# A change to a kernel

A Trainium2 kernel in Tile for eight cores. Each change is traced through the code before it is run; then its result is given, and at the end why.

## The inputs

From the reference program:

~~~python
kernel_name = 'mk_prb_d1_jaxref_r8_b80a78'
~~~

The reference program's inputs, by name, type and shape, before any split over the cores:

~~~text
L0_attn_x: bfloat16 [2, 2048, 128]
L0_attn_W_spin: bfloat16 [128, 128]
L0_attn_b_spin: bfloat16 [128]
L0_attn_W_global: bfloat16 [128, 128]
L0_attn_W_J: bfloat16 [128, 128]
L0_attn_beta: bfloat16 [1]
L0_ffn_Wg: bfloat16 [16, 128]
L0_ffn_bg: bfloat16 [16]
L0_ffn_Wgu: bfloat16 [16, 128, 256]
L0_ffn_bgu: bfloat16 [16, 256]
L0_ffn_Wd: bfloat16 [16, 128, 128]
L0_ffn_bd: bfloat16 [16, 128]
~~~

## The kernel

This version passes the check below. Lines that stand in the diff are not repeated here, as marked.

~~~python
import numpy as np
import ml_dtypes
from concourse import mybir, bass
from concourse.libnrt import logical_to_physical_core_id, PhysicalAddress, get_dma_mask_from_physical
A = mybir.ActivationFunctionType
ALU = mybir.AluOpType
AX = mybir.AxisListType
ET = mybir.EngineType
BF = mybir.dt.bfloat16
F16 = mybir.dt.float16
F32 = mybir.dt.float32
I32 = mybir.dt.int32
U32 = mybir.dt.uint32
U16 = mybir.dt.uint16
def input_shard_spec():
    return {"L0_attn_x": ("core_a", ("core_b", "hbm"), None)}
def consts():
    p = np.arange(128)
    cb = np.zeros((128, 528), np.float32)
    cb[:, 0:128] = np.eye(128)
    cb[:, 128:256] = (p[:, None] < p[None, :])
    cb[:, 256:384] = np.eye(128) - 1.0 / 128
    cb[0:16, 384:400] = np.eye(16)
    cb[16, 384:400] = 1.0
    cb[:, 400:528] = np.tile(64.0 * np.arange(16), 8)[None, :]
    ch = np.zeros((128, 352), np.float32)
    ch[:, 0:128] = (p[:, None] % 16 == p[None, :] % 16)
    ch[:, 128:136] = (p[:, None] // 16 == np.arange(8)[None, :])
    ch[:, 136:152] = np.arange(16)[None, :]
    ch[:, 152:216] = 16.0 * np.arange(64)[None, :]
    ch[:, 216:224] = p[:, None] + 128.0 * np.array([0, 0, 1, 1, 0, 0, 1, 1])[None, :]
    ch[0:16, 224:352] = (np.arange(16)[:, None] == p[None, :] % 16)
    return cb.astype(ml_dtypes.bfloat16), ch.astype(np.float16)
def phys(logical, node4):
    return logical_to_physical_core_id(logical, node4, trn_type="TRN2")
def kernel(tc, ins, outs):
    nc = tc.nc
    x = ins["L0_attn_x"][0]
    out = outs[0]
    cbn, chn = consts()
    cb_d = nc.inline_tensor(cbn, name="cb_d")
    ch_d = nc.inline_tensor(chn, name="ch_d")
    with tc.sbuf_pool(name="sb", bufs=1) as sb, tc.psum_pool(name="ps", bufs=1) as ps:
        def T(shape, dt, name):
            return sb.tile(shape, dt, name=name)
        def PS(shape, dt, tag, bufs, name):
            return ps.tile(shape, dt, name=name, tag=tag, bufs=bufs)
        def M(shape, dt, name):
            return PS(shape, dt, "M", 3, name)
        every = T([128, 2, 8, 256], BF, "every")
        KR = T([128, 3, 512], BF, "KR")
        V = T([128, 4, 512], BF, "V")
        V4 = V[:].rearrange("p s (c h) -> p s c h", c=4)
        xo = T([128, 4, 128], BF, "xo")
        cb = T([128, 528], BF, "cb")
        ch = T([128, 352], F16, "ch")
        ws = T([128, 128], BF, "ws")
        wj = T([128, 128], BF, "wj")
        wgl = T([128, 128], BF, "wgl")
        wgt = T([16, 128], BF, "wgt")
        bcol = T([128, 1], BF, "bcol")
        beta = T([128, 1], BF, "beta")
        bg = T([128, 16], BF, "bg")
        bgu = T([17, 256], BF, "bgu")
# ... lines 65 to 86 stand in the diff
        eh = cb[0:17, 384:400]
        e64 = cb[0:1, 400:528]
        sel = ch[:, 0:128]
        maskc = ch[:, 128:136]
        iota16 = ch[:, 136:152]
# ... lines 92 to 97 stand in the diff
        nc.vector.memset(eps[:], 1e-5)
        nc.scalar.preload_act_table_set("natural_log_exp_and_others")
        dispi = T([128, 130], U16, "dispi")
# ... lines 101 to 393 stand in the diff
~~~

## The check

Each version is built for the chip and then run in the instruction-level simulator with its race detector on. The run must end, and the outputs must be finite and agree with the reference within bounds. A version can fail by a data race, a semaphore race, a deadlock, NaN or inf, wrong values, a read of memory that it has not written, or a refusal by the build. The simulator fills memory that was never written with NaN and refuses most reads of bytes that still belong to an earlier tile. Tile gives a tile its slot at its first write; tiles of one tag take their slots in the order in which the code first writes them, while other ready work may be reordered; a deadlock over slots is found when the kernel is built.

## Change 1, to the kernel above

~~~diff
--- before.py
+++ after.py
@@ -65,22 +65,19 @@
         bd = T([16, 128], BF, "bd")
         Wgu = T([128, 16, 256], BF, "Wgu")
         Wd = T([128, 16, 128], BF, "Wd")
+        Wgu_v = ins["L0_ffn_Wgu"].rearrange("e h f -> h e f")
+        Wd_v = ins["L0_ffn_Wd"].rearrange("e f h -> f e h")
         nc.sync.dma_start(out=xo[:], in_=x.rearrange("(p c) h -> p c h", p=128))
-        nc.sync.dma_start(out=cb[:], in_=cb_d[:, :])
         nc.sync.dma_start(out=wj[:], in_=ins["L0_attn_W_J"][:, :])
         nc.sync.dma_start(out=ws[:], in_=ins["L0_attn_W_spin"][:, :])
+        nc.sync.dma_start(out=cb[:], in_=cb_d[:, :])
         nc.sync.dma_start(out=wgt[:], in_=ins["L0_ffn_Wg"][:, :])
         nc.sync.dma_start(out=bcol[:], in_=ins["L0_attn_b_spin"][:].rearrange("(p o) -> p o", o=1))
         nc.sync.dma_start(out=bg[:], in_=ins["L0_ffn_bg"][:].rearrange("(o e) -> o e", o=1).broadcast_to([128, 16]))
         nc.sync.dma_start(out=ch[:], in_=ch_d[:, :])
-        nc.sync.dma_start(out=Wgu[:], in_=ins["L0_ffn_Wgu"].rearrange("e h f -> h e f"))
         nc.gpsimd.memset(bgu[:], 1.0)
         nc.gpsimd.memset(bgu[:, 0::2], 0.0)
         nc.sync.dma_start(out=bgu[0:16, :], in_=ins["L0_ffn_bgu"][:, :])
-        nc.sync.dma_start(out=Wd[:], in_=ins["L0_ffn_Wd"].rearrange("e f h -> f e h"))
-        nc.sync.dma_start(out=wgl[:], in_=ins["L0_attn_W_global"][:, :])
-        nc.sync.dma_start(out=bd[:], in_=ins["L0_ffn_bd"][:, :])
-        nc.sync.dma_start(out=beta[:], in_=ins["L0_attn_beta"][:].rearrange("(o e) -> o e", o=1).broadcast_to([128, 1]))
         ident = cb[:, 0:128]
         Ut = cb[:, 128:256]
         Cm = cb[:, 256:384]
@@ -92,6 +89,8 @@
         iota16a = ch[:, 152:216]
         tok = ch[:, 216:224]
         rep = ch[0:16, 224:352]
+        warm = T([128, 512], BF, "warm")
+        nc.vector.memset(warm[:], 0.0)
         ones = T([128, 128], BF, "ones")
         nc.vector.memset(ones[:], 1.0)
         eps = T([128, 1], F32, "eps")
@@ -101,293 +100,398 @@
         nc.gpsimd.memset(dispi[:, 128:130], 0)
         combi = T([128, 66], U16, "combi")
         nc.gpsimd.memset(combi[:, 64:66], 0)
-        with tc.collective(replica_groups=[list(range(8))], shared_outs=[every[:], KR[:], V[:]], sems=4) as cc:
-            sem_k, sem_v, sem_a, sem_b = cc.sems
-            bst = T([128, 4, 6], F32, "bst")
-            mv = T([128, 4, 2], F32, "mv")
+        tasks = []
+        def at(t, fn, *a):
+            tasks.append((t, len(tasks), fn, a))
+        D = {}
+        bst = T([128, 4, 6], F32, "bst")
+        mv = T([128, 4, 2], F32, "mv")
+        lo = T([128, 4], F32, "lo")
+        ro = T([128, 4], F32, "ro")
+        xnT = T([128, 512], BF, "xnT")
+        xoT = T([128, 512], BF, "xoT")
+        def warmup(n):
+            w = PS([128, 512], F32, "S", 2, "w")
+            for _ in range(n):
+                nc.tensor.matmul(w[:], warm[:, 0:128], warm[:], start=True, stop=True)
+        def ln_stats():
             for b in range(4):
                 nc.vector.bn_stats(bst[:, b, :], xo[:, b, :])
             for b in range(4):
                 nc.vector.bn_aggr(mv[:, b, :], bst[:, b, :])
-            lo = T([128, 4], F32, "lo")
-            ro = T([128, 4], F32, "ro")
             nc.scalar.activation(lo[:], mv[:, :, 1], A.Ln, bias=eps[:, 0:1])
             nc.scalar.activation(ro[:], lo[:], A.Exp, scale=-0.5)
+            nc.scalar.preload_act_table_set("exp_and_others")
+        def ln_apply():
             for b in range(4):
                 nc.vector.tensor_scalar(V4[:, 0, b, :], xo[:, b, :], mv[:, b, 0:1], ro[:, b:b + 1], ALU.subtract, ALU.mult)
             pt2 = M([128, 512], BF, "pt2")
             for b in range(4):
                 nc.tensor.transpose(pt2[:, b * 128:(b + 1) * 128], V4[:, 0, b, :], ident)
-            xnT = T([128, 512], BF, "xnT")
-            nc.vector.tensor_copy(xnT[:], pt2[:])
+            D["pt2"] = pt2
+        def ln_out():
+            nc.vector.tensor_copy(xnT[:], D["pt2"][:])
             nc.vector.memset(V4[:, 0, :, 0], 1.0)
+        def exchange():
             for arm in tc.SwitchCoreId([ET.Pool], n=256):
                 lgc = arm.logical
                 rk = lgc % 8
                 me = int(arm) % 128
-                for (dst, src, sm) in ((KR, xnT, sem_k), (V, V, sem_v)):
+                for (dst, src, sm) in ((KR, xnT, D["sem_k"]), (V, V, D["sem_v"])):
                     for d in range(1, 4):
                         peer = phys(lgc - rk + (rk // 4) * 4 + (rk + d) % 4, arm.node_id_4)
                         pa_ = PhysicalAddress.from_phys(peer, node_id=arm.node_id_4)
                         o = dst[:, 3 - d, :] if dst is KR else dst[:, 4 - d, :]
                         i = src[:] if dst is KR else src[:, 0, :]
-                        cc.remote_dma(o, i, remote_sem=sm, pid=pa_.pnc, routing_id=pa_.rid,
-                                      dma_engine_mask=get_dma_mask_from_physical(me, peer))
-            cc.wait_inc(sem_k, 48, acquire=[KR[:]])
-            cc.wait_inc(sem_v, 48, acquire=[V[:, 1:4, :]])
+                        D["cc"].remote_dma(o, i, remote_sem=sm, pid=pa_.pnc, routing_id=pa_.rid,
+                                           dma_engine_mask=get_dma_mask_from_physical(me, peer))
+            D["cc"].wait_inc(D["sem_k"], 48, acquire=[KR[:]])
+            D["cc"].wait_inc(D["sem_v"], 48, acquire=[V[:, 1:4, :]])
+            for (o, i) in ((Wgu[:, 0:8, :], Wgu_v[:, 0:8, :]), (Wd[:, 0:8, :], Wd_v[:, 0:8, :]),
+                           (Wgu[:, 8:16, :], Wgu_v[:, 8:16, :]), (Wd[:, 8:16, :], Wd_v[:, 8:16, :])):
+                w = nc.sync.dma_start(out=o, in_=i)
+                tc.add_manual_dep(w.ins, D["vready"].ins.name) if False else None
+            nc.sync.dma_start(out=wgl[:], in_=ins["L0_attn_W_global"][:, :])
+            nc.sync.dma_start(out=bd[:], in_=ins["L0_ffn_bd"][:, :])
+            nc.sync.dma_start(out=beta[:], in_=ins["L0_attn_beta"][:].rearrange("(o e) -> o e", o=1).broadcast_to([128, 1]))
+        at(-1.0, warmup, 6)
+        at(1.1, ln_stats)
+        at(2.9, ln_apply)
+        at(4.0, ln_out)
+        at(4.3, exchange)
+        T1 = T([128, 128], BF, "T1")
+        MT = T([128, 128], BF, "MT")
+        cq = T([128, 1], F32, "cq")
+        wgh = T([128, 16], BF, "wgh")
+        wgo = T([128, 16], BF, "wgo")
+        def prep_q1():
             pw = PS([128, 128], F32, "G", 1, "pw")
             nc.tensor.matmul(pw[:], wj[:], ws[:], start=True, stop=True)
             t10 = T([128, 1], F32, "t10")
-            nc.vector.tensor_copy(t10[:], pw[:, 0:1])
-            T1 = T([128, 128], BF, "T1")
-            nc.vector.tensor_scalar(T1[:], pw[:], t10[:, 0:1], None, ALU.subtract)
+            nc.scalar.mul(t10[:], pw[:, 0:1], -1.0)
+            nc.scalar.activation(T1[:], pw[:], A.Identity, bias=t10[:, 0:1])
+        def prep_q2():
             pw2 = PS([128, 129], F32, "U", 1, "pw2")
             nc.tensor.matmul(pw2[:, 0:128], ws[:], T1[:], start=True, stop=True)
             nc.tensor.matmul(pw2[:, 128:129], T1[:], bcol[:], start=True, stop=True)
-            MT = T([128, 128], BF, "MT")
             nc.scalar.copy(MT[:], pw2[:, 0:128])
-            cq = T([128, 1], F32, "cq")
             nc.scalar.copy(cq[:], pw2[:, 128:129])
+        def raw_T():
             pt = M([128, 512], BF, "pt")
             for b in range(4):
                 nc.tensor.transpose(pt[:, b * 128:(b + 1) * 128], xo[:, b, :], ident)
-            xoT = T([128, 512], BF, "xoT")
-            nc.scalar.copy(xoT[:], pt[:])
+            D["pt"] = pt
+        def raw_out():
+            nc.vector.tensor_copy(xoT[:], D["pt"][:])
+        def prep_g1():
             pgw = PS([128, 16], BF, "G", 1, "pgw")
             nc.tensor.transpose(pgw[:], wgt[:], ident[0:16, 0:16])
             wgT = T([128, 16], BF, "wgT")
             nc.scalar.copy(wgT[:], pgw[:])
             pgc = PS([128, 16], F32, "G", 1, "pgc")
             nc.tensor.matmul(pgc[:], Cm, wgT[:], start=True, stop=True)
-            wgh = T([128, 16], BF, "wgh")
             nc.scalar.copy(wgh[:], pgc[:])
-            wgo = T([128, 16], BF, "wgo")
-            nc.vector.tensor_tensor(wgo[:], pgc[:], wgh[:], op=ALU.subtract)
+            D["pgc"] = pgc
+        def prep_g2():
+            nc.vector.tensor_tensor(wgo[:], D["pgc"][:], wgh[:], op=ALU.subtract)
+        at(1.9, prep_q1)
+        at(2.5, raw_T)
+        at(2.7, prep_q2)
+        at(2.75, prep_g1)
+        at(2.85, raw_out)
+        at(3.3, prep_g2)
+        QT = T([128, 512], BF, "QT")
+        def queries():
+            pq = PS([128, 512], F32, "U", 1, "pq")
+            nc.tensor.matmul(pq[:], MT[:], xnT[:], start=True, stop=True)
+            nc.scalar.activation(QT[:, 0:256], pq[:, 0:256], A.Identity, bias=cq[:, 0:1])
+            nc.scalar.activation(QT[:, 256:512], pq[:, 256:512], A.Identity, bias=cq[:, 0:1])
+        at(4.2, queries)
+        O = PS([128, 512], F32, "O", 1, "O")
+        def keys(c):
+            if c < 4:
+                return xnT[:, c * 128:(c + 1) * 128]
+            return KR[:, c // 4 - 1, (c % 4) * 128:(c % 4 + 1) * 128]
+        def score(hf, u):
+            S = PS([128, 2, 256], F32, "S", 2, "S")
+            for i in range(2):
+                nc.tensor.matmul(S[:, i, :], keys(2 * u + i), QT[:, 256 * hf:256 * hf + 256], start=True, stop=True)
+            e = sb.tile([128, 2, 256], BF, name="e", tag="e", bufs=6)
+            nc.scalar.activation(e[:], S[:], A.Exp, scale=float(1.0 / np.sqrt(128.0)))
+            D["e", hf, u] = e
+        def accum(hf, u):
+            e = D["e", hf, u]
+            for i in range(2):
+                c = 2 * u + i
+                nc.tensor.matmul(O[:, 256 * hf:256 * hf + 256], V4[:, c // 4, c % 4, :], e[:, i, :],
+                                 start=(hf == 0 and c == 0), stop=(c == 15), skip_group_check=True)
+        lg = T([128, 4, 16], F32, "lg")
+        lg2 = T([128, 4, 16], F32, "lg2")
+        m8 = T([128, 4, 8], F32, "m8")
+        i8 = T([128, 4, 8], U32, "i8")
+        oh = T([128, 8, 16], BF, "oh")
+        ohf = oh[:].rearrange("p g e -> p (g e)")
+        oh4 = oh[:].rearrange("p (f g) e -> p f g e", f=2)
+        sl = T([128, 8], I32, "sl")
+        wk = T([128, 4, 2], BF, "wk")
+        wh = T([128, 4, 2], BF, "wh")
+        xg = [T([128, 516], BF, f"xg{q}") for q in range(4)]
+        def logits():
             pl = M([128, 4, 16], F32, "pl")
             for b in range(4):
                 nc.tensor.matmul(pl[:, b, :], xoT[:, b * 128:(b + 1) * 128], wgh[:], start=True, stop=False)
                 nc.tensor.matmul(pl[:, b, :], xoT[:, b * 128:(b + 1) * 128], wgo[:], start=False, stop=True)
-            pq = PS([128, 512], F32, "U", 1, "pq")
-            nc.tensor.matmul(pq[:], MT[:], xnT[:], start=True, stop=True)
-            QT = T([128, 512], BF, "QT")
-            nc.vector.tensor_scalar(QT[:, 0:256], pq[:, 0:256], cq[:, 0:1], None, ALU.add)
-            nc.scalar.activation(QT[:, 256:512], pq[:, 256:512], A.Identity, bias=cq[:, 0:1])
-            O = PS([128, 512], F32, "O", 1, "O")
-            def keys(c):
-                if c < 4:
-                    return xnT[:, c * 128:(c + 1) * 128]
-                return KR[:, c // 4 - 1, (c % 4) * 128:(c % 4 + 1) * 128]
-            def score(hf, u):
-                S = PS([128, 2, 256], F32, "S", 2, "S")
-                for i in range(2):
-                    nc.tensor.matmul(S[:, i, :], keys(2 * u + i), QT[:, 256 * hf:256 * hf + 256], start=True, stop=True)
-                e = sb.tile([128, 2, 256], BF, name="e", tag="e", bufs=6)
-                nc.scalar.activation(e[:], S[:], A.Exp, scale=float(1.0 / np.sqrt(128.0)))
-                return e
-            def accum(hf, u, e):
-                for i in range(2):
-                    c = 2 * u + i
-                    nc.tensor.matmul(O[:, 256 * hf:256 * hf + 256], V4[:, c // 4, c % 4, :], e[:, i, :],
-                                     start=(hf == 0 and c == 0), stop=(c == 15), skip_group_check=True)
-            own = [score(hf, u) for hf in range(2) for u in range(2)]
-            lg = T([128, 4, 16], F32, "lg")
-            nc.vector.tensor_tensor(lg[:], pl[:], ro[:].rearrange("p (b o) -> p b o", o=1).broadcast_to([128, 4, 16]), op=ALU.mult)
-            lg2 = T([128, 4, 16], F32, "lg2")
+            D["pl"] = pl
+        def top2():
+            nc.vector.tensor_tensor(lg[:], D["pl"][:], ro[:].rearrange("p (b o) -> p b o", o=1).broadcast_to([128, 4, 16]), op=ALU.mult)
             nc.vector.tensor_tensor(lg2[:], lg[:], bg[:].rearrange("p (o e) -> p o e", o=1).broadcast_to([128, 4, 16]), op=ALU.add)
-            m8 = T([128, 4, 8], F32, "m8")
-            i8 = T([128, 4, 8], U32, "i8")
             for b in range(4):
                 nc.vector.max(m8[:, b, :], lg2[:, b, :])
             for b in range(4):
                 nc.vector.max_index(i8[:, b, :], m8[:, b, :], lg2[:, b, :])
-            oh = T([128, 8, 16], BF, "oh")
             nc.vector.tensor_tensor(oh[:].rearrange("p (b k) e -> p b k e", k=2),
                                     iota16.rearrange("p (a c e) -> p a c e", a=1, c=1).broadcast_to([128, 4, 2, 16]),
                                     i8[:, :, 0:2].rearrange("p b (k o) -> p b k o", o=1).broadcast_to([128, 4, 2, 16]), op=ALU.is_equal)
-            ohf = oh[:].rearrange("p g e -> p (g e)")
-            oh4 = oh[:].rearrange("p (f g) e -> p f g e", f=2)
-            pp = M([128, 164], F32, "pp")
-            pp4 = pp[:, 0:128].rearrange("p (f g e) -> p f g e", f=2, g=4)
-            cnt = pp[:, 128:160].rearrange("p (f e) -> p f e", f=2)
-            nc.tensor.matmul(pp[:, 0:128], ones[0:1, :], e64, start=True, stop=False)
+        def positions():
+            pp = M([128, 128], F32, "pp")
+            pp4 = pp[:].rearrange("p (f g e) -> p f g e", f=2, g=4)
+            nc.tensor.matmul(pp[:], ones[0:1, :], e64, start=True, stop=False)
             for g in range(3):
                 nc.tensor.matmul(pp4[:, :, g + 1:4, :], ones[:], oh4[:, :, g:g + 1, :].broadcast_to([128, 2, 3 - g, 16]),
                                  start=False, stop=False)
-            nc.tensor.matmul(pp[:, 0:128], Ut, ohf, start=False, stop=True)
+            nc.tensor.matmul(pp[:], Ut, ohf, start=False, stop=True)
             so = T([128, 8, 16], F32, "so")
-            nc.vector.tensor_tensor(so[:], pp[:, 0:128].rearrange("p (g e) -> p g e", g=8), oh[:], op=ALU.mult)
-            sl = T([128, 8], F32, "sl")
-            nc.vector.tensor_reduce(sl[:], so[:], AX.X, ALU.add)
-            sli = T([128, 8], I32, "sli")
-            nc.vector.tensor_copy(sli[:], sl[:])
+            nc.vector.tensor_tensor(so[:], pp[:].rearrange("p (g e) -> p g e", g=8), oh[:], op=ALU.mult)
+            with nc.allow_low_precision("integers"):
+                nc.vector.tensor_reduce(sl[:], so[:], AX.X, ALU.add)
             sbi = T([128, 8], I32, "sbi")
-            nc.vector.tensor_single_scalar(sbi[:], sli[:], 15, ALU.bitwise_and)
+            nc.vector.tensor_single_scalar(sbi[:], sl[:], 15, ALU.bitwise_and)
             sai = T([128, 8], I32, "sai")
-            nc.vector.tensor_single_scalar(sai[:], sli[:], 4080, ALU.bitwise_and)
+            nc.vector.tensor_single_scalar(sai[:], sl[:], 4080, ALU.bitwise_and)
             Bo = T([128, 8, 16], F16, "Bo")
             nc.vector.tensor_tensor(Bo[:], iota16.rearrange("p (o e) -> p o e", o=1).broadcast_to([128, 8, 16]),
                                     sbi[:].rearrange("p (g o) -> p g o", o=1).broadcast_to([128, 8, 16]), op=ALU.is_equal)
             Bt = T([128, 8, 16], F16, "Bt")
+            Ao = T([128, 8, 64], F16, "Ao")
+            pi = M([16, 128], F32, "pi")
             nc.vector.tensor_tensor(Bt[:], Bo[:], tok.rearrange("p (g o) -> p g o", o=1).broadcast_to([128, 8, 16]), op=ALU.mult)
-            Ao = T([128, 8, 64], F16, "Ao")
-            nc.vector.tensor_tensor(Ao[:], iota16a.rearrange("p (o e) -> p o e", o=1).broadcast_to([128, 8, 64]),
-                                    sai[:].rearrange("p (g o) -> p g o", o=1).broadcast_to([128, 8, 64]), op=ALU.is_equal)
-            pi = M([16, 128], F32, "pi")
             for hf in range(2):
+                g4 = slice(4 * hf, 4 * hf + 4)
+                nc.vector.tensor_tensor(Ao[:, g4, :], iota16a.rearrange("p (o e) -> p o e", o=1).broadcast_to([128, 4, 64]),
+                                        sai[:, g4].rearrange("p (g o) -> p g o", o=1).broadcast_to([128, 4, 64]), op=ALU.is_equal)
                 for g in range(4):
                     nc.tensor.matmul(pi[:, 64 * hf:64 * hf + 64], Bt[:, 4 * hf + g, :], Ao[:, 4 * hf + g, :], start=(g == 0), stop=(g == 3))
+            D["pi"] = pi
+        def dispatch():
             pis = T([16, 128], F16, "pis")
-            nc.vector.tensor_copy(pis[:], pi[:])
+            nc.vector.tensor_copy(pis[:], D["pi"][:])
             pr = M([128, 128], F32, "pr")
             nc.tensor.matmul(pr[:], rep, pis[:], start=True, stop=True)
             nc.vector.tensor_scalar(dispi[:, 0:128], pr[:], 255.0, None, ALU.min)
+            for q in range(4):
+                nc.gpsimd.indirect_copy(xg[q][:], xnT[:, 256 * (q // 2):256 * (q // 2) + 256], dispi[:, 32 * q:32 * q + 33], True)
+        def combine_idx():
             cr = T([128, 8, 8], F16, "cr")
             nc.vector.tensor_tensor(cr[:], maskc.rearrange("p (o e) -> p o e", o=1).broadcast_to([128, 8, 8]),
                                     sl[:].rearrange("p (g o) -> p g o", o=1).broadcast_to([128, 8, 8]), op=ALU.mult)
             pc = M([128, 64], F32, "pc")
             nc.tensor.matmul(pc[:], sel, cr[:].rearrange("p g e -> p (g e)"), start=True, stop=True)
             nc.vector.tensor_scalar(combi[:, 0:64], pc[:], 1023.0, None, ALU.min)
-            xg = []
-            for q in range(4):
-                t = T([128, 516], BF, f"xg{q}")
-                nc.gpsimd.indirect_copy(t[:], xnT[:, 256 * (q // 2):256 * (q // 2) + 256], dispi[:, 32 * q:32 * q + 33], True)
-                xg.append(t)
+        def top2_weights():
             dv = T([128, 4], F32, "dv")
             nc.vector.tensor_sub(dv[:], m8[:, :, 0], m8[:, :, 1])
             tw = T([128, 4], F32, "tw")
             nc.scalar.activation(tw[:], dv[:], A.Tanh, scale=0.5)
-            wk = T([128, 4, 2], BF, "wk")
-            nc.vector.tensor_scalar(wk[:, :, 0], tw[:], 0.5, 0.5, ALU.mult, ALU.add)
-            nc.vector.tensor_scalar(wk[:, :, 1], tw[:], -0.5, 0.5, ALU.mult, ALU.add)
-            yT = [T([128, 1024], BF, f"yT{hf}") for hf in range(2)]
-            Gk = [None, None]
-            def experts(hf):
-                for qq in range(2):
-                    e0 = 8 * qq
-                    src = xg[2 * hf + qq]
-                    pg = PS([128, 8, 64], F32, "G", 1, "pg")
-                    pu = PS([128, 8, 64], F32, "U", 1, "pu")
-                    nc.tensor.matmul(pg[:], bgu[0:16, 0::2], eh[0:16, e0:e0 + 8].rearrange("p (j o) -> p j o", o=1).broadcast_to([16, 8, 64]), start=True, stop=False)
-                    for j in range(8):
-                        nc.tensor.matmul(pg[:, j, :], Wgu[:, e0 + j, 0::2], src[:, j * 64:(j + 1) * 64], start=False, stop=(j == 7))
-                    nc.tensor.matmul(pu[:], bgu[:, 1::2], eh[:, e0:e0 + 8].rearrange("p (j o) -> p j o", o=1).broadcast_to([17, 8, 64]), start=True, stop=False)
-                    for j in range(8):
-                        nc.tensor.matmul(pu[:, j, :], Wgu[:, e0 + j, 1::2], src[:, j * 64:(j + 1) * 64], start=False, stop=(j == 7))
-                    pgf = pg[:].rearrange("p j s -> p (j s)")
-                    puf = pu[:].rearrange("p j s -> p (j s)")
-                    t = sb.tile([128, 512], BF, name="t", tag="t", bufs=2)
-                    nc.scalar.activation(t[:], pgf, A.Tanh, scale=0.851)
-                    u = sb.tile([128, 512], BF, name="u", tag="u", bufs=2)
-                    nc.vector.tensor_scalar(u[:], puf, -6.0, 8.0, ALU.max, ALU.min)
-                    gu = sb.tile([128, 512], BF, name="gu", tag="gu", bufs=2)
-                    nc.vector.scalar_tensor_tensor(gu[:], pgf, 7.0, u[:], op0=ALU.min, op1=ALU.mult)
-                    t1 = sb.tile([128, 512], BF, name="t1", tag="t1", bufs=2)
-                    nc.vector.tensor_scalar(t1[:], t[:], 0.5, 0.5, ALU.mult, ALU.add)
-                    h = sb.tile([128, 512], BF, name="h", tag="h", bufs=2)
-                    nc.vector.tensor_tensor(h[:], gu[:], t1[:], op=ALU.mult)
-                    py = M([128, 8, 64], F32, "py")
-                    for j in range(8):
-                        nc.tensor.matmul(py[:, j, :], Wd[:, e0 + j, :], h[:, j * 64:(j + 1) * 64], start=(j == 0), stop=(j == 7), skip_group_check=True)
-                    nc.scalar.copy(yT[hf][:, 512 * qq:512 * qq + 512], py[:].rearrange("p j s -> p (j s)"))
-                G = T([128, 516], BF, f"G{hf}")
-                nc.gpsimd.indirect_copy(G[:], yT[hf][:], combi[:, 32 * hf:32 * hf + 33], True)
-                Gk[hf] = G
-            for i, e in enumerate(own):
-                accum(i // 2, i % 2, e)
-            for u in range(2, 8):
-                accum(0, u, score(0, u))
-            experts(0)
-            wbc = T([128, 2, 512], BF, "wbc")
+            for (w, f) in ((wk, 0.5), (wh, 0.25)):
+                nc.vector.tensor_scalar(w[:, :, 0], tw[:], f, f, ALU.mult, ALU.add)
+                nc.vector.tensor_scalar(w[:, :, 1], tw[:], -f, f, ALU.mult, ALU.add)
+        cwT = T([16, 512], BF, "cwT")
+        wbc = T([128, 2, 512], BF, "wbc")
+        def weights_cw():
             ohw = T([128, 8, 16], BF, "ohw")
             nc.vector.tensor_tensor(ohw[:], oh[:], wk[:].rearrange("p b (k o) -> p (b k) o", o=1).broadcast_to([128, 8, 16]), op=ALU.mult)
             pcw = M([16, 512], F32, "pcw")
             for b in range(4):
                 for k in range(2):
                     nc.tensor.matmul(pcw[:, b * 128:(b + 1) * 128], ohw[:, 2 * b + k, :], ident, start=(k == 0), stop=(k == 1))
-            cwT = T([16, 512], BF, "cwT")
             nc.scalar.copy(cwT[:], pcw[:])
-            for hf in range(2):
-                pb_ = M([128, 512], F32, "pb_")
-                for gg in range(4):
-                    b, k = 2 * hf + gg // 2, gg % 2
-                    nc.tensor.matmul(pb_[:, gg * 128:(gg + 1) * 128], wk[:, b, k:k + 1].broadcast_to([128, 128]), ident, start=True, stop=True)
-                nc.vector.tensor_copy(wbc[:, hf, :], pb_[:])
+        def weights_bc(hf):
+            pb_ = M([128, 512], F32, "pb_")
+            for gg in range(4):
+                b, k = 2 * hf + gg // 2, gg % 2
+                nc.tensor.matmul(pb_[:, gg * 128:(gg + 1) * 128], wh[:, b, k:k + 1].broadcast_to([128, 128]), ident, start=True, stop=True)
+            nc.scalar.copy(wbc[:, hf, :], pb_[:])
+        at(3.5, logits)
+        at(4.1, top2)
+        at(5.6, positions)
+        at(8.2, dispatch)
+        at(8.6, combine_idx)
+        at(8.8, top2_weights)
+        at(9.5, weights_cw)
+        at(10.5, weights_bc, 0)
+        at(11.5, weights_bc, 1)
+        yT = [T([128, 1024], BF, f"yT{hf}") for hf in range(2)]
+        Gk = [T([128, 516], BF, f"G{hf}") for hf in range(2)]
+        def ex_gu(q):
+            e0 = 8 * (q % 2)
+            src = xg[q]
+            pg = PS([128, 8, 64], F32, "G", 1, "pg")
+            pu = PS([128, 8, 64], F32, "U", 1, "pu")
+            nc.tensor.matmul(pu[:], bgu[:, 1::2], eh[:, e0:e0 + 8].rearrange("p (j o) -> p j o", o=1).broadcast_to([17, 8, 64]), start=True, stop=False)
+            nc.tensor.matmul(pg[:], bgu[0:16, 0::2], eh[0:16, e0:e0 + 8].rearrange("p (j o) -> p j o", o=1).broadcast_to([16, 8, 64]), start=True, stop=False)
+            for j in range(8):
+                nc.tensor.matmul(pu[:, j, :], Wgu[:, e0 + j, 1::2], src[:, j * 64:(j + 1) * 64], start=False, stop=(j == 7))
+            for j in range(8):
+                nc.tensor.matmul(pg[:, j, :], Wgu[:, e0 + j, 0::2], src[:, j * 64:(j + 1) * 64], start=False, stop=(j == 7))
+            D["pg", q] = pg[:].rearrange("p j s -> p (j s)")
+            D["pu", q] = pu[:].rearrange("p j s -> p (j s)")
+        def ex_act(q):
+            t = sb.tile([128, 512], BF, name="t", tag="t", bufs=2)
+            nc.scalar.activation(t[:], D["pg", q], A.Tanh, scale=0.851)
+            D["t", q] = t
+        def ex_dve(q):
+            u = sb.tile([128, 512], BF, name="u", tag="u", bufs=2)
+            nc.vector.tensor_scalar(u[:], D["pu", q], -6.0, 8.0, ALU.max, ALU.min)
+            gu = sb.tile([128, 512], BF, name="gu", tag="gu", bufs=2)
+            nc.vector.scalar_tensor_tensor(gu[:], D["pg", q], 7.0, u[:], op0=ALU.min, op1=ALU.mult)
+            h = sb.tile([128, 512], BF, name="h", tag="h", bufs=2)
+            nc.vector.tensor_tensor(h[:], gu[:], D["t", q][:], op=ALU.mult)
+            D["gu", q] = gu
+            D["h", q] = h
+        def ex_y(q):
+            e0 = 8 * (q % 2)
+            py = M([128, 8, 64], F32, "py")
+            for (n, src) in enumerate((D["gu", q], D["h", q])):
+                for j in range(8):
+                    nc.tensor.matmul(py[:, j, :], Wd[:, e0 + j, :], src[:, j * 64:(j + 1) * 64],
+                                     start=(n == 0 and j == 0), stop=(n == 1), skip_group_check=True)
+            nc.scalar.copy(yT[q // 2][:, 512 * (q % 2):512 * (q % 2) + 512], py[:].rearrange("p j s -> p (j s)"))
+        def ex_gather(hf):
+            nc.gpsimd.indirect_copy(Gk[hf][:], yT[hf][:], combi[:, 32 * hf:32 * hf + 33], True)
+        for q in range(4):
+            t0 = 10.0 + 1.6 * q
+            at(t0, ex_gu, q)
+            at(t0 + 0.9, ex_act, q)
+            at(t0 + 1.0, ex_dve, q)
+            at(t0 + 2.6, ex_y, q)
+            if q % 2:
+                at(t0 + 3.3, ex_gather, q // 2)
+        wT = T([128, 256], BF, "wT")
+        wscT = wT[:, 0:128]
+        wglT = wT[:, 128:256]
+        base = T([128, 4, 128], F32, "base")
+        betaf = T([128, 1], F32, "betaf")
+        wsc = T([128, 128], BF, "wsc")
+        smc = T([128, 1], BF, "smc")
+        def prep_w1():
             ws0 = T([128, 1], F32, "ws0")
-            nc.vector.tensor_copy(ws0[:], ws[:, 0:1])
-            wsc = T([128, 128], BF, "wsc")
-            nc.vector.tensor_scalar(wsc[:], ws[:], ws0[:, 0:1], None, ALU.subtract)
+            nc.gpsimd.tensor_copy(ws0[:], ws[:, 0:1])
+            nc.gpsimd.tensor_scalar(wsc[:], ws[:], ws0[:, 0:1], None, ALU.subtract)
+        def prep_w2():
             pws = M([128, 256], BF, "pws")
             nc.tensor.transpose(pws[:, 0:128], wsc[:], ident)
             nc.tensor.transpose(pws[:, 128:256], wgl[:], ident)
-            wT = T([128, 256], BF, "wT")
             nc.vector.tensor_copy(wT[:], pws[:])
-            wscT = wT[:, 0:128]
-            wglT = wT[:, 128:256]
+        def mean1():
             pm = M([128, 1], F32, "pm")
             for c in range(16):
                 nc.tensor.matmul(pm[:], V4[:, c // 4, c % 4, :], ones[:, 0:1], start=(c == 0), stop=(c == 15))
             mcol = T([128, 1], BF, "mcol")
-            nc.vector.tensor_scalar(mcol[:], pm[:], 1.0 / 2048.0, None, ALU.mult)
+            nc.scalar.mul(mcol[:], pm[:], 1.0 / 2048.0)
+            D["mcol"] = mcol
+        def mean2():
             pm2 = M([128, 1], F32, "pm2")
-            nc.tensor.matmul(pm2[:], wscT, mcol[:], start=True, stop=True)
-            smc = T([128, 1], BF, "smc")
+            nc.tensor.matmul(pm2[:], wscT, D["mcol"][:], start=True, stop=True)
             nc.vector.tensor_tensor(smc[:], pm2[:], bcol[:], op=ALU.add)
+        def mean3():
             pm3 = M([1, 128], F32, "pm3")
-            nc.tensor.matmul(pm3[:], smc[:], wglT, start=True, stop=False)
+            nc.tensor.matmul(pm3[:], bcol[:], ident, start=True, stop=False)
             nc.tensor.matmul(pm3[:], bcol[:], ident, start=False, stop=False)
-            nc.tensor.matmul(pm3[:], bcol[:], ident, start=False, stop=True)
+            nc.tensor.matmul(pm3[:], smc[:], wglT, start=False, stop=True)
             grow = T([1, 128], BF, "grow")
-            nc.vector.tensor_copy(grow[:], pm3[:])
+            nc.scalar.copy(grow[:], pm3[:])
+            D["grow"] = grow
+        def mean4():
             pbs = M([128, 4, 128], F32, "pbs")
-            nc.tensor.matmul(pbs[:], ones[0:1, :], grow[:].rearrange("p (o h) -> p o h", o=1).broadcast_to([1, 4, 128]), start=True, stop=False)
-            for b in range(4):
-                nc.tensor.matmul(pbs[:, b, :], xnT[:, b * 128:(b + 1) * 128], wscT, start=False, stop=(b == 3))
-            base = T([128, 4, 128], F32, "base")
-            nc.vector.tensor_copy(base[:], pbs[:])
-            betaf = T([128, 1], F32, "betaf")
-            nc.vector.tensor_copy(betaf[:], beta[:])
-            ov = out.rearrange("b n h -> (b n h)").rearrange("(r p f q) -> p f r q", r=8, p=128, f=2)
-            def finish_half(hf, sem):
-                OT = T([128, 256], BF, f"OT{hf}")
-                nc.vector.tensor_copy(OT[:], O[:, 256 * hf:256 * hf + 256])
-                pa = M([128, 258], F32, "pa")
-                for bl in range(2):
-                    nc.tensor.matmul(pa[:, 256 + bl:257 + bl], OT[:, bl * 128:(bl + 1) * 128], ident[:, 0:1], start=(bl == 0), stop=True, skip_group_check=True)
-                for bl in range(2):
-                    nc.tensor.matmul(pa[:, bl * 128:(bl + 1) * 128], OT[:, bl * 128:(bl + 1) * 128], wscT, start=False, stop=True, skip_group_check=True)
-                rd = T([128, 2], F32, f"rd{hf}")
-                nc.vector.reciprocal(rd[:], pa[:, 256:258])
-                ag = T([128, 2, 128], F32, f"ag{hf}")
-                for bl in range(2):
-                    nc.vector.scalar_tensor_tensor(ag[:, bl, :], pa[:, bl * 128:(bl + 1) * 128], rd[:, bl:bl + 1], base[:, 2 * hf + bl, :], op0=ALU.mult, op1=ALU.add)
-                th = T([128, 256], F32, f"th{hf}")
-                nc.scalar.activation(th[:], ag[:].rearrange("p b h -> p (b h)"), A.Tanh, scale=betaf[:, 0:1])
-                Gw = T([128, 512], BF, f"Gw{hf}")
-                nc.vector.tensor_tensor(Gw[:], Gk[hf][:, 0:512], wbc[:, hf, :], op=ALU.mult)
-                R = M([128, 2, 128], F32, "R")
-                for bl in range(2):
-                    b = 2 * hf + bl
-                    nc.tensor.matmul(R[:, bl, :], xoT[:, b * 128:(b + 1) * 128], ident, start=(bl == 0), stop=False, skip_group_check=True)
-                    nc.tensor.matmul(R[:, bl, :], cwT[:, b * 128:(b + 1) * 128], bd[:], start=False, stop=True, skip_group_check=True)
-                for bl in range(2):
-                    for k in range(2):
-                        nc.tensor.matmul(R[:, bl, :], Gw[:, (2 * bl + k) * 128:(2 * bl + k + 1) * 128], ident, start=False, stop=(k == 1), skip_group_check=True)
-                nc.vector.tensor_tensor(every[:, hf, 0, :], R[:].rearrange("p b h -> p (b h)"), th[:], op=ALU.add)
-                for arm in tc.SwitchCoreId([ET.Pool, ET.SP], n=256):
-                    lgc = arm.logical
-                    rk = lgc % 8
-                    me = int(arm) % 128
-                    zero = phys(lgc - rk, arm.node_id_4)
-                    if rk == 0:
-                        cc.wait_inc(sem, sum(bin(get_dma_mask_from_physical(phys(lgc + r, arm.node_id_4), zero)).count("1")
-                                             for r in range(1, 8)), acquire=[every[:, hf, 1:8, :]])
-                        nc.sync.dma_start(out=ov[:, hf, :, :], in_=every[:, hf, :, :])
-                    else:
-                        pa_ = PhysicalAddress.from_phys(zero, node_id=arm.node_id_4)
-                        cc.remote_dma(every[:, hf, rk, :], every[:, hf, 0, :], remote_sem=sem, pid=pa_.pnc, routing_id=pa_.rid,
-                                      dma_engine_mask=get_dma_mask_from_physical(me, zero))
-            finish_half(0, sem_a)
-            for u in range(2, 8):
-                accum(1, u, score(1, u))
-            experts(1)
-            finish_half(1, sem_b)
+            for b in range(4):
+                nc.tensor.matmul(pbs[:, b, :], xnT[:, b * 128:(b + 1) * 128], wscT, start=(b == 0), stop=False, skip_group_check=True)
+            nc.tensor.matmul(pbs[:], ones[0:1, :], D["grow"][:].rearrange("p (o h) -> p o h", o=1).broadcast_to([1, 4, 128]), start=False, stop=True, skip_group_check=True)
+            nc.scalar.copy(base[:], pbs[:])
+            nc.gpsimd.tensor_copy(betaf[:], beta[:])
+        at(5.0, prep_w1)
+        at(12.0, prep_w2)
+        at(12.2, mean1)
+        at(12.6, mean2)
+        at(13.0, mean3)
+        at(13.4, mean4)
+        ov = out.rearrange("b n h -> (b n h)").rearrange("(r p f q) -> p f r q", r=8, p=128, f=2)
+        def fin_attn(hf):
+            OT = T([128, 256], BF, f"OT{hf}")
+            nc.scalar.copy(OT[:], O[:, 256 * hf:256 * hf + 256])
+            pa = M([128, 258], F32, "pa")
+            for bl in range(2):
+                nc.tensor.matmul(pa[:, 256 + bl:257 + bl], OT[:, bl * 128:(bl + 1) * 128], ident[:, 0:1], start=(bl == 0), stop=True, skip_group_check=True)
+            for bl in range(2):
+                nc.tensor.matmul(pa[:, bl * 128:(bl + 1) * 128], OT[:, bl * 128:(bl + 1) * 128], wscT, start=False, stop=True, skip_group_check=True)
+            rd = T([128, 2], F32, f"rd{hf}")
+            nc.vector.reciprocal(rd[:], pa[:, 256:258])
+            ag = T([128, 2, 128], F32, f"ag{hf}")
+            for bl in range(2):
+                nc.vector.scalar_tensor_tensor(ag[:, bl, :], pa[:, bl * 128:(bl + 1) * 128], rd[:, bl:bl + 1], base[:, 2 * hf + bl, :], op0=ALU.mult, op1=ALU.add)
+            th = T([128, 256], F32, f"th{hf}")
+            nc.scalar.activation(th[:], ag[:].rearrange("p b h -> p (b h)"), A.Tanh, scale=betaf[:, 0:1])
+            D["th", hf] = th
+        def fin_moe(hf):
+            R = M([128, 2, 128], F32, "R")
+            for bl in range(2):
+                b = 2 * hf + bl
+                nc.tensor.matmul(R[:, bl, :], xoT[:, b * 128:(b + 1) * 128], ident, start=(bl == 0), stop=False, skip_group_check=True)
+                nc.tensor.matmul(R[:, bl, :], cwT[:, b * 128:(b + 1) * 128], bd[:], start=False, stop=False, skip_group_check=True)
+            Gw = T([128, 512], BF, f"Gw{hf}")
+            nc.vector.tensor_tensor(Gw[:], Gk[hf][:, 0:512], wbc[:, hf, :], op=ALU.mult)
+            for bl in range(2):
+                for k in range(2):
+                    nc.tensor.matmul(R[:, bl, :], Gw[:, (2 * bl + k) * 128:(2 * bl + k + 1) * 128], ident, start=False, stop=(k == 1), skip_group_check=True)
+            nc.vector.tensor_tensor(every[:, hf, 0, :], R[:].rearrange("p b h -> p (b h)"), D["th", hf][:], op=ALU.add)
+        def send(hf):
+            sem = D["sem_a"] if hf == 0 else D["sem_b"]
+            cc = D["cc"]
+            for arm in tc.SwitchCoreId([ET.Pool, ET.SP], n=256):
+                lgc = arm.logical
+                rk = lgc % 8
+                me = int(arm) % 128
+                zero = phys(lgc - rk, arm.node_id_4)
+                if rk == 0:
+                    cc.wait_inc(sem, sum(bin(get_dma_mask_from_physical(phys(lgc + r, arm.node_id_4), zero)).count("1")
+                                         for r in range(1, 8)), acquire=[every[:, hf, 1:8, :]])
+                    nc.sync.dma_start(out=ov[:, hf, :, :], in_=every[:, hf, :, :])
+                else:
+                    pa_ = PhysicalAddress.from_phys(zero, node_id=arm.node_id_4)
+                    cc.remote_dma(every[:, hf, rk, :], every[:, hf, 0, :], remote_sem=sem, pid=pa_.pnc, routing_id=pa_.rid,
+                                  dma_engine_mask=get_dma_mask_from_physical(me, zero))
+        at(5.4, score, 0, 0)
+        at(5.41, score, 0, 1)
+        at(6.0, score, 1, 0)
+        at(6.3, score, 1, 1)
+        at(6.8, accum, 0, 0)
+        at(7.0, accum, 0, 1)
+        at(7.2, score, 0, 2)
+        at(7.5, accum, 1, 0)
+        at(7.7, score, 0, 3)
+        at(7.9, accum, 1, 1)
+        for i, (hf, u) in enumerate([(hf, u) for hf in range(2) for u in range(2, 8)]):
+            if i >= 2:
+                at(7.2 + 0.55 * i + 0.3, score, hf, u)
+            at(7.2 + 0.55 * i + 0.9, accum, hf, u)
+        at(12.9, fin_attn, 0)
+        at(17.3, fin_attn, 1)
+        at(16.9, fin_moe, 0)
+        at(17.0, send, 0)
+        at(20.2, fin_moe, 1)
+        at(20.3, send, 1)
+        with tc.collective(replica_groups=[list(range(8))], shared_outs=[every[:], KR[:], V[:]], sems=4) as cc:
+            D["cc"] = cc
+            D["sem_k"], D["sem_v"], D["sem_a"], D["sem_b"] = cc.sems
+            with tc.manual_schedule(engines={ET.PE, ET.Activation, ET.DVE}):
+                for (_, _, fn, a) in sorted(tasks, key=lambda k: k[:2]):
+                    fn(*a)
~~~

### Trace

1. Hunks in order.
 - Load hunk: `cb` moves after `ws`. The `Wgu`, `Wd`, `wgl`, `bd` and `beta` loads leave the prologue, and views `Wgu_v` and `Wd_v` are added.
 - Warm hunk: new SBUF tile `warm` [128,512] BF, memset to 0.
 - Main hunk: the straight-line body becomes closures registered with `at(t, fn, ...)`, sorted by time and run under `tc.manual_schedule(engines={ET.PE, ET.Activation, ET.DVE})`. PSUM tags are M (3), S (2), G, U, O (1 each). Semaphores are `sem_k`, `sem_v`, `sem_a`, `sem_b`. New operands include `wh`, an I32 `sl`, Pool copies for `ws0` and `betaf`, and a Pool subtract for `wsc`.

2. The trace order is `sorted(tasks, key=lambda k: k[:2])`, so calls run by time and then by registration. By hand:
 - −1.0 warmup, 1.1 ln_stats, 1.9 prep_q1, 2.5 raw_T, 2.7 prep_q2, 2.75 prep_g1, 2.85 raw_out, 2.9 ln_apply, 3.3 prep_g2, 3.5 logits.
 - 4.0 ln_out, 4.1 top2, 4.2 queries, 4.3 exchange, 5.0 prep_w1, 5.4 and 5.41 scores, 5.6 positions, 6.0 to 7.9 scores and accums, 8.2 dispatch, 8.6 combine_idx, 8.8 top2_weights, 9.5 weights_cw.
 - 10.0 ex_gu(0), 10.9 ex_act(0), 11.0 ex_dve(0), 11.6 ex_gu(1), 12.0 prep_w2, 12.2 mean1, 12.5 ex_act(1), 12.6 ex_y(0), ex_dve(1) and mean2, 12.9 fin_attn(0), 13.0 mean3, 13.2 ex_gu(2), 13.4 mean4.
 - 14.9 ex_gather(0), 16.9 fin_moe(0), 17.0 send(0), 17.3 fin_attn(1), 17.4 ex_y(3), 18.1 ex_gather(1), 20.2 fin_moe(1), 20.3 send(1).

3. Loads. Does any use precede its moved load? `Wgu` and `Wd` are loaded in `exchange` at 4.3 and first read at 10.0 and 12.6. `wgl` is read at 12.0, `bd` at 16.9, `beta` in mean4 at 13.4. All come later. `D["vready"]` is never set, but it sits in the true branch of `... if False else None`, which Python does not evaluate. Closed.

4. PSUM space. M takes 3 banks, S 2, and G, U, O one each: 8 banks of 2 KiB, which is all of them. `w` is [128,512] F32, exactly one bank. Closed by the sum.

5. Could the fixed PE order deadlock on a slot? G holds pw, pgw, pgc, then pg. `pgc` is last read in prep_g2 at 3.3 and pg starts at 10.0. For U, `pq` is read at 4.2, and pu(0) at 10.0 is read by ex_dve(0) at 11.0, before ex_gu(1) at 11.6. pu(1) is read at 12.6, before 13.2; pu(2) at 14.2, before 14.8. Early M allocations run pt, pt2, pl, pp, pi, pr. `pp` wants pt's slot, whose reader raw_out ran at 2.85. `pi` wants pt2's, whose reader ran at 4.0. In these runs every reuse comes after the old tile's last reader in the same order, so no cycle appears.

6. Scores. S has two slots, and each `e` activation directly follows its matmuls. Before accum(0,0), four `e` tiles are live in six slots; score(0,2) makes at most five. The O bank gets `start` only at `hf == 0 and c == 0`, and accum(0,0) at 6.8 precedes accum(1,0) at 7.5. By the Trainium skill's PSUM page the first flag clears the bits over the whole bank, so half 1's first matmul overwrites its own clean columns. Closed.

7. Exchange. Are KR and V read before arrival? `keys(4)` is first read by score(0,2) at 7.2, traced after `wait_inc(..., 48, acquire=[KR[:]])`. `V4` slot 0 has its ones column memset in ln_out at 4.0, before the send of `V[:, 0, :]`. Three peers supply the waits as before. Closed.

8. Expert arithmetic. h is now gu·t, and py sums Wd·gu + Wd·gu·t, twice the old value. `wh` uses 0.25 instead of 0.5, which restores it, while `cwT` keeps `wk` at 0.5 for the bias. In py, `start` occurs only at n=0, j=0. The later j find cleared bits and overwrite, and n=1 accumulates. Closed.

9. `sl` as I32 in `tensor_reduce`: sums are integers below 2^24 and the call is inside `allow_low_precision`. Pool operands `ws`, `ws0`, `wsc`, `beta`, `betaf` are all SBUF, so the rule that GpSimd cannot touch PSUM is kept.

10. fin_attn(0) at 12.9, operand by operand.
 - `O[:, 0:256]`: the last half-0 accum is i=5 at 7.2+2.75+0.9 = 10.85, earlier.
 - `wscT`: prep_w2 at 12.0, earlier.
 - `base[:, 2 * hf + bl, :]` in the `scalar_tensor_tensor` for `ag`: who writes it? The only writer is `nc.scalar.copy(base[:], pbs[:])` in mean4, registered by `at(13.4, mean4)`.
 - `scale=betaf[:, 0:1]`: the only writer is `nc.gpsimd.tensor_copy(betaf[:], beta[:])`, also in mean4.
 Since 12.9 < 13.4, both reads are traced before their only writes.

11. Could the dependency tracking repair that order? `base` and `betaf` are created once, before the tasks run, and no earlier line writes them. A read traced first makes the later write a write-after-read, so the write is held behind the read. DVE and ACT are also in the `manual_schedule` set, where mean4's ACT copy into `base` follows fin_attn(0)'s ACT Tanh. Before the change the order was the reverse: `nc.vector.tensor_copy(base[:], pbs[:])` and the `betaf` copy stood ahead of `finish_half(0, sem_a)`. A tile gets its slot at its first write, so at the read `base` has neither slot nor contents. The fault stands on every schedule and every core.

12. Remaining places. fin_attn(1) at 17.3 reads `base` after 13.4, and half 1's last accum is 14.15. fin_moe(0) at 16.9 follows gather 0 at 14.9 and th at 12.9. fin_moe(1) at 20.2 follows gather 1 at 18.1. The `mcol` and `grow` chains run 12.2, 12.6, 13.0, 13.4 in order. No second fault.

13. Ranking. The one certain fault is the read of `base`, then of `betaf`, in half 0's attention finish. Slots, semaphores and arithmetic close. If the read were let through, NaN would follow into `ag`, `th` and the output, but the unwritten read itself is met first. The forecast is a read of never-written memory.

Verdict before the run: it reads memory that it has not written, or goes out of bounds (chance of passing: 4 in 100).

### Result

The version read memory that it had not written, or went out of bounds.

~~~text
concourse.bass_interp.WorkerFailure: Worker process crashed during simulation: 1 (exit code 1), 2 (exit code 1), 3 (exit code 1), 4 (exit code 1), 5 (exit code 1), 6 (exit code 1), 7 (exit code 1), 8 (exit code 1)
Worker 1 raised RuntimeError: Attempt to read data for sbuf tensor base_171 (id: 59) accessed memory that's uninitialized
(The other workers' errors are in this exception's `raised`, and on stderr.)
~~~

## Trying a fix

Step 10 found this fault. The message's `base_171`, which is uninitialized, is the `base` of `fin_attn(0)`, traced at 12.9 while `mean4` writes it at 13.4; all 8 workers crashed, Worker 1 on this tile. Tracing `fin_attn(0)` after `mean4` supplies both `base` and `betaf`.

~~~diff
--- before.py
+++ after.py
@@ -484,5 +484,5 @@
                 at(7.2 + 0.55 * i + 0.3, score, hf, u)
             at(7.2 + 0.55 * i + 0.9, accum, hf, u)
-        at(12.9, fin_attn, 0)
+        at(13.5, fin_attn, 0)
         at(17.3, fin_attn, 1)
         at(16.9, fin_moe, 0)
~~~

At 13.5 the half-0 finish follows `mean4` and still precedes `fin_moe(0)` at 16.9, which needs `th`. Its `pa` takes an M slot after `pbs`, and every earlier M tile has its last reader traced by then, so no slot cycle appears. `fin_attn(1)` at 17.3 already reads after 13.4. The total of 8 banks stays. What remains is a race or a numerical slip in the rewritten arithmetic that the crash hid; none shows on recounting. Chance of passing: 87 in 100.

The patched version passed the check.

The pass confirms that `base` is written before `fin_attn(0)` reads it. No run tested `betaf` alone, and the patched version was not run on a chip. The patch cures the fault. It gives up the place of `fin_attn(0)` ahead of `mean3`, `score(1, 6)`, `accum(1, 5)`, `ex_gu(2)` and `mean4` in the fixed order. Moving `mean3` and then `mean4` to times between `mean2` at 12.6 and `fin_attn(0)` at 12.9 would also put both writes before the reads; no run here tried that.

## Why change 1 failed

The deciding rule is that most reads, those of `base` and `betaf` here included, need an earlier write of the same bytes through the same tile; it comes from the check and the code. Before the change, the copies into `base` and `betaf` stood ahead of `finish_half(0, sem_a)`, which protected both reads. A chip would be harmed too: by the code's order half 0 would use whatever those SBUF bytes held (not run).

The trace in hindsight. The forecast was right. Step 10 decided it, and step 11 rightly makes the later copy a write after a read. Recounted, 10.85, 14.15, 14.9, 17.4, 18.1 and the 8 PSUM banks hold.

Of step 11's "neither slot nor contents", only the second half is borne out: the message proves missing contents, but the build finished and the simulator named an SBUF tensor, so the missing slot is not shown. Step 13's NaN in the output was not run.

`betaf`, the trace's second tile at fault, was not named in the printed message; the patched version does not have that fault, since `fin_attn(0)` at 13.5 now follows mean4. Its pass also leaves steps 5 to 9 uncontradicted in the simulator.

To carry over. When straight-line code is recast as closures sorted by hand-given times, compare each reader's time with that of the first writer of the bytes it reads; at equal times the order of registration decides. Dependency tracking follows the emitted order and cannot make an earlier read wait for a later first write.
